# A change to a kernel

A Trainium2 kernel in raw Bass. Each change is traced through the code before it is run; then its result is given, and at the end why.

## The inputs

The reference program's inputs, by name, type and shape:

~~~text
x: float32 [6250, 128]
src: int32 [200000]
dst: int32 [200000]
edge_weight: float32 [200000]
L0_gnn_weight: float32 [3, 128, 128]
L0_gnn_w_ih: float32 [384, 128]
L0_gnn_w_hh: float32 [384, 128]
L0_gnn_b_ih: float32 [384]
L0_gnn_b_hh: float32 [384]
L1_gnn_W0: float32 [128, 128]
L1_gnn_b0: float32 [128]
L1_gnn_W1: float32 [128, 128]
L1_gnn_b1: float32 [128]
L1_gnn_W2: float32 [128, 128]
L1_gnn_b2: float32 [128]
~~~

## The kernel

This version passes the check below. Parts that the changes do not touch are left out, as marked.

~~~python
from contextlib import ExitStack
import concourse.bass as bass
from concourse import mybir
F32 = mybir.dt.float32
I32 = mybir.dt.int32
I16 = mybir.dt.int16
F16 = mybir.dt.float16
BF16 = mybir.dt.bfloat16
ALU = mybir.AluOpType
ACT = mybir.ActivationFunctionType
P = 128
N_NODES = 6250
# ... lines 13 to 22 left out
TILES = -(-N_NODES // P)
NODES = TILES * P
FULL = N_NODES // P
TAIL = N_NODES - FULL * P
GROUPS = 14
GW = NODES // GROUPS
# ... lines 29 to 39 left out
ROW_BUFS = 10
# ... lines 41 to 43 left out
RUNS = len(RUN_LENGTHS)
REST = RUN_PAIRS - (RUNS - 1) * P
assert 2 * REST == P
ROUNDS = sum(RUN_LENGTHS)
# ... lines 48 to 51 left out
WIN = 2
SLOTS = P
SHARE = SLOTS // WIN
OWN = SHARE - 1
LANES = 112
# ... lines 57 to 66 left out
BUFS = 2
UNIT = 4
UNITS = BATCH // UNIT
WPARTS = 3
KINDS = 1 + WPARTS
SPAN = WIN * LANES
STRIP_BATCHES = SUB // WIN // BATCH
STRIPS_PER_GATHER = SPAN // SUB
BATCHES = STRIPS_PER_GATHER * STRIP_BATCHES
# ... lines 76 to 78 left out
PT = TILES // PAIRS
# ... lines 80 to 84 left out
CHUNK = 4
CHUNKS = [(c, min(CHUNK, TILES - c)) for c in range(0, TILES, CHUNK)]
NC = len(CHUNKS)
SECOND_BANKS = [1, 2, 3, 5] * 3 + [1]
THIRD_BANKS = [6, 7, 6, 7, 0, 6, 7, 0, 6, 7, 6, 7, 6]
def gnn_program(nc, x, src, dst, firsts, nodes, edges, edge_weight, gnn_w, w_ih, w_hh, b_ih, b_hh,
                W0, b0, W1, b1, W2, b2, out):
    ctx = ExitStack()
    with ctx:
        def sb(name, shape, dt=F32):
            return ctx.enter_context(nc.sbuf_tensor(name, shape, dt))
        def sem(name):
            return ctx.enter_context(nc.semaphore(name))
# ... lines 98 to 100 left out
        x_keep = nc.dram_tensor("x_keep", [P, NODES], F32).ap()
# ... lines 102 to 108 left out
        xT = sb("xT", [P, NODES])
# ... lines 110 to 113 left out
        Y = sb("Y", [P, TILES, P])
        ring_flat = sb("ring", [P, (WIN * STRIPS_PER_GATHER + 1) * ROW])[:, :]
        ident = sb("ident", [P, P])
# ... lines 117 to 157 left out
        take_now = sb("take_now", [LANES, WIN], I32)
# ... lines 159 to 166 left out
        own_row = sb("own_row", [LANES, WIN, GATHERS], I32)
        own_key = sb("own_key", [LANES, WIN, GATHERS + 1])
        own_lo = sb("own_lo", [LANES, WIN, GATHERS + 1])
# ... lines 170 to 191 left out
        src_r, dst_r = fallback(0, I32), fallback(1, I32)
        w_r, same, both, junk = (fallback(i) for i in range(2, 6))
        tjunk = fallback(6, F32, STRIPS - 1)
        ps = ctx.enter_context(nc.psum_tensor("ps", [P, 8, 512], F32))
# ... lines 196 to 201 stand in the diff
        s_bv = sem("s_bv")
        s_scw = sem("s_scw")
        s_scc = sem("s_scc")
        s_scattered = sem("s_scattered")
        s_slab = [sem(f"s_slab{s}") for s in range(SLABS)]
        s_used = sem("s_used")
        s_setp = sem("s_setp")
        s_warm = sem("s_warm")
        s_pad = sem("s_pad")
        s_xt = sem("s_xt")
# ... lines 212 to 220 left out
        s_keep = sem("s_keep")
# ... lines 222 to 251 left out
        s_leap = sem("s_leap")
# ... lines 253 to 255 left out
        s_take = sem("s_take")
        s_wsrc = sem("s_wsrc")
        s_own = sem("s_own")
        s_key = sem("s_key")
# ... lines 260 to 273 left out
        s_cola = sem("s_cola")
        s_colv = sem("s_colv")
# ... lines 276 to 302 left out
        s_act = sem("s_act")
        s_mark_dve = sem("s_mark_dve")
        s_mark_pool = sem("s_mark_pool")
        s_mark_pe = sem("s_mark_pe")
# ... lines 307 to 313 stand in the diff
        INDEX_STEPS = 3
        OWN_TILES = 4
        COL_STEPS = 2 * WPARTS
        HOT = 2 + WPARTS
# ... lines 318 to 323 stand in the diff
        START = 1
        FREE = 2
        SC = 8
        SC_FIRST = 11
# ... lines 328 to 336 left out
        def y_base(l, per_first):
            return per_first + NC * (l - 1) if l else 0
# ... lines 339 to 349 left out
        y_flat = Y[:, :, :].rearrange("p t f -> p (t f)")
        ROWS = 3
        widths = [ROWS * LANES, 2 * (2 + WPARTS) * LANES, 5 * SLOTS, 2 * 3 * SLOTS, BUFS * BATCH * P // 2,
# ... lines 353 to 355 left out
        transposed, columns, stages, edges_now, hot_lo, hot, near, run_nodes = (shared[:, starts_at[i]:starts_at[i + 1]] for i in range(8))
        transposed = transposed.rearrange("p (k w) -> p k w", k=ROWS)
        columns = columns.bitcast(BF16).rearrange("p (b k w t) -> p b k w t", b=2, k=2 + WPARTS, t=2)
# ... lines 359 to 383 left out
        def stage(i, dt=F32):
            v = stages[0:LANES, i * SLOTS:(i + 1) * SLOTS]
            return v if dt == F32 else v.bitcast(dt)
        key_now, lo_now, int_now, hits, weights_now = range(5)
        def weights_of(par):
            return edges_now[:, par, :, 1:2].rearrange("p e o -> p (e o)")
        def nodes_of(par, d):
            return edges_now[:, par, d * SHARE:d * SHARE + OWN, 2:3].bitcast(I16)[:, :, 0:1].rearrange("p e o -> p (e o)")
# ... lines 392 to 395 left out
        AGG_BANK, COLUMN_BANK, RZ_BANK, IH_BANK = 4, 5, 6, 7
# ... lines 397 to 410 left out
        def tile_cols(t, n=1):
            return slice(t * P, (t + n) * P)
        block = ctx.enter_context(nc.Block())
        @block.sync
# ... lines 415 to 428 stand in the diff
                        n = (first + l) * GROUPS + g
                        for s, (h0, h1) in enumerate(SLAB_TILES):
                            sp.wait_ge(s_used, SLABS * n + s + 1)
# ... lines 432 to 448 left out
            def store_strips(i, weighted):
                for par in range(2):
                    for b in range(STRIPS_PER_GATHER):
# ... lines 452 to 459 left out
                        else:
                            sp.sem_inc(s_sw[STRIPS_PER_GATHER * par + b], 16)
# ... lines 462 to 465 left out
            def spans_done():
# ... lines 467 to 470 left out
                sp.wait_ge(s_bmm, UNITS * (BUFS + BATCHES * GATHERS))
                sp.wait_ge(s_hot, HOT * BATCHES * GATHERS)
                sp.wait_ge(s_colp, GATHERS + 1)
                sp.wait_ge(s_wsrc, 16 * WIN * (GATHERS + 2))
                for buf in range(2):
                    sp.wait_ge(s_near[buf], 16 * ((GATHERS + 4 - buf) // 2))
                sp.wait_ge(s_colv, COL_STEPS * (GATHERS + 1))
                sp.wait_ge(s_keep, 16)
# ... lines 479 to 481 left out
            with sp.If(fits):
# ... lines 483 to 495 left out
                sp.dma_start(resT, x_keep).then_inc(s_kept, 16)
# ... lines 497 to 528 left out
                sp.dma_start(out[FULL * P:N_NODES, :], res_tile(FULL)[0:TAIL, :]).then_inc(s_out, 16)
                sp.wait_ge(s_out, 16 * (PAIRS + 2))
            with sp.Else():
                spans_done()
                sp.wait_ge(s_fgv, START + GV * GATHERS)
                sp.dma_start(xT[:, :], x_keep).then_inc(s_kept, 16)
# ... lines 535 to 549 left out
                sp.wait_ge(s_keep, 16)
                sp.dma_start(resT, x_keep).then_inc(s_kept, 16)
                layer_streams(adj_w, 0, N_LAYERS)
                layer_streams(adj_c, N_LAYERS, N_LAYERS)
                for j, (c, n) in enumerate(CHUNKS):
# ... lines 555 to 558 left out
                    else:
                        sp.dma_start(out[FULL * P:N_NODES, :], out_buf[0:TAIL, FULL, :]).then_inc(s_out, 16)
                sp.wait_ge(s_out, 16 * NC)
        @block.gpsimd
        def _(pool):
# ... lines 564 to 571 left out
            pool.memset(ident[:, :], 0.0).then_inc(s_const, 1)
            pool.memset(earlier[:, :], 1.0).then_inc(s_const, 1)
            pool.wait_ge(s_const, 2)
            pool.affine_select(out=ident[:, :], in_=ident[:, :], compare_op=ALU.not_equal, fill=1.0,
# ... lines 576 to 593 left out
            pool.iota(own_i[:, :, :], pattern=[[1, WIN], [WIN * LANES, GATHERS]], base=0, channel_multiplier=WIN)\
                .then_inc(s_const, 1)
            pool.memset(own_key[:, :, GATHERS:GATHERS + 1], 0.0).then_inc(s_const, 1)
            pool.memset(own_lo[:, :, GATHERS:GATHERS + 1], 0.0).then_inc(s_const, 1)
            def add_own(t, par):
                pool.tensor_copy(stage(weights_now), weights_of(par)).then_inc(s_own, 1)
# ... lines 600 to 606 stand in the diff
                    ins.then_inc(s_index, 1)
                    pool.wait_ge(s_index, INDEX_STEPS * g + made[0])
                    pool.sem_inc(s_mark_pool, 1)
                pool.wait_ge(s_leap, g + 1)
# ... lines 611 to 616 stand in the diff
                pool.indirect_dma_start(out=near[:, buf, :], out_offset=None,
                                        in_=nodes.rearrange("(e o) -> e o", o=1),
                                        in_offset=bass.IndirectOffsetOnAxis(ap=leap_i[:, buf:buf + 1], axis=0))\
                    .then_inc(s_near[buf], 16)
            def take_places(g, buf):
                pool.wait_ge(s_steps, WIN * (g + 1))
                pool.sem_inc(s_mark_pool, 1)
                pool.tensor_scalar(take_now[:, :], steps_in[:, :], leap_start[:, buf:buf + 1], float(N_EDGES - OWN),
                                   ALU.add, ALU.min).then_inc(s_take, 1)
                pool.wait_ge(s_take, g + 1)
                pool.sem_inc(s_mark_pool, 1)
            def gather(par, d):
                pool.indirect_dma_start(out=edges_now[:, par, d * SHARE:d * SHARE + OWN, :].bitcast(I32)
                                        .rearrange("p e k -> p (e k)"), out_offset=None, in_=edges,
                                        in_offset=bass.IndirectOffsetOnAxis(ap=take_now[:, d:d + 1], axis=0))\
                    .then_inc(s_wsrc, 16)
            def make_columns(t, par):
                made = [0]
                def col_step(ins):
                    made[0] += 1
                    ins.then_inc(s_colv, 1)
                    pool.wait_ge(s_colv, COL_STEPS * t + made[0])
                    pool.sem_inc(s_mark_pool, 1)
                pool.wait_ge(s_cola, t + 1)
                pool.sem_inc(s_mark_pool, 1)
                def twice(v):
                    return v.rearrange("p k (w o) -> p k w o", o=1)
                rest = transposed[:, 2:3, :]
                col_step(pool.tensor_copy(columns[:, par, 0:2, :, :],
                                          twice(transposed[:, 0:2, :]).to_broadcast([P, 2, LANES, 2])))
                for p in range(WPARTS):
                    part = columns[:, par, 2 + p:3 + p, :, :]
                    col_step(pool.tensor_copy(part, twice(rest).to_broadcast([P, 1, LANES, 2])))
                    if p < WPARTS - 1:
                        col_step(pool.tensor_tensor(twice(rest), twice(rest), part[:, :, :, 0:1], ALU.subtract))
                assert made[0] == COL_STEPS
            for par in range(2):
# ... lines 654 to 673 stand in the diff
                    pool.wait_ge(s_key, OWN_TILES + KEY_STEPS * (t + 2))
                    pool.wait_ge(s_colp, t + 1)
                    pool.sem_inc(s_mark_pool, 1)
                    add_own(t + 1, 1 - par)
                    take_places(t + 2, par)
                    if isinstance(t, int) and 0 <= t + 2 - (GATHERS - RUN_SPANS) < RUN_SPANS:
# ... lines 680 to 683 left out
                    if isinstance(t, int) and t == GATHERS - 3:
                        pool.dma_start(takes.rearrange("(s p) -> p s", p=LANES), span_take, allow_slow_non_contiguous=True)\
                            .then_inc(s_shuf, 16)
                    if isinstance(t, int) and t == GATHERS - 2:
                        deal_takes()
                    if isinstance(t, int) and t == GATHERS - 1:
                        gather_runs()
                    for d, k in enumerate(FETCH_AT):
                        pool.wait_ge(s_bmm, UNITS * (BUFS + BATCHES * t + k))
                        pool.sem_inc(s_mark_pool, 1)
                        gather(par, d)
                    make_columns(t + 1, 1 - par)
                    near_rows(t + 3, 1 - par)
                    pool.wait_ge(s_bmm, UNITS * (BUFS + BATCHES * t + NEAR_AT))
                    pool.sem_inc(s_mark_pool, 1)
                    gather_near(1 - par)
# ... lines 700 to 722 left out
            for buf in range(2):
                pool.wait_ge(s_near[buf], 16 * ((GATHERS + 4 - buf) // 2))
# ... lines 725 to 748 left out
            with pool.Else():
                pool.wait_ge(s_zero, 16 * 2 * STRIPS)
                with pool.Fori(0, BLOCKS) as b:
                    pool.wait_ge(s_bv, START + BV * (b + 1))
                    pool.sem_inc(s_mark_pool, 1)
# ... lines 754 to 759 left out
                    pool.sem_inc(s_scattered, 1)
        @block.tensor
        def _(pe):
            pe.sem_inc(s_used, SLABS)
            pe.sem_inc(s_used_h, 2 * HALVES)
            pe.sem_inc(s_evac, FREE)
            pe.sem_inc(s_act, FREE)
            pe.sem_inc(s_gate, FREE)
            for s in (s_gv, s_rz, s_n, s_ye, s_ye1, s_bv, s_scattered, s_frz, s_fgv, s_fn, s_fev, s_fgate, s_norm0, s_norm1):
                pe.sem_inc(s, START)
            pe.sem_inc(s_bmm, UNITS * BUFS)
            pe.sem_inc(s_bev, EV * UNITS)
            for s in (*s_sw, *s_sh):
                pe.sem_inc(s, 16)
            pe.sem_inc(s_cent, AHEAD)
            pe.wait_ge(s_const, N_CONST)
            def node_major(layer, w):
                for j, (c, n) in enumerate(CHUNKS):
                    pe.wait_ge(s_ye, START + NC * layer + max(j - 1, 0))
                    for k in range(n):
                        to, xt = ps[:, 6 + j % 2, k * P:(k + 1) * P], xT[:, tile_cols(c + k)]
                        if w is None:
                            mm = pe.transpose(to, xt, ident[:, :])
                        else:
                            mm = pe.matmul(to, xt, w, start=True, stop=True)
                    mm.then_inc(s_yp, 1)
                pe.wait_ge(s_ye, START + NC * layer + NC)
                pe.sem_inc(s_mark_pe, 1)
            def node_chunks(layer, lo, hi, banks):
                for j in range(lo, hi):
                    c, n = CHUNKS[j]
                    users = [i for i in range(j) if banks[i] == banks[j]]
                    if users:
                        pe.wait_ge(s_ye, START + NC * (layer - 1) + users[-1] + 1)
# ... lines 794 to 797 left out
                    for k in range(n):
                        mm = pe.transpose(ps[:, banks[j], k * P:(k + 1) * P], xT[:, tile_cols(c + k)], ident[:, :])
                    mm.then_inc(s_yp, 1)
            def aggregate(n, bank, last=True, slabs=range(SLABS), chunks_of=None, chunks_in_bank=0,
                          skipped=0):
                pe.wait_ge(s_evac, n + 1)
                for s in slabs:
                    h0, h1 = SLAB_TILES[s]
                    pe.wait_ge(s_slab[s], 16 * (n - skipped + 1))
                    for h in range(h0, h1):
                        if chunks_of is not None and (h % CHUNK == 0 or h == h0):
                            pe.wait_ge(s_ye, START + NC * (chunks_of - 1) + max(h // CHUNK + 1, chunks_in_bank))
                        mm = pe.matmul(ps[:, bank, 0:GW], Y[:, h, :], slab(s)[:, :, h - h0, :],
                                       start=(h == 0), stop=(last and h == TILES - 1))
                    mm.then_inc(s_used, 1)
            def gates(n, par, g):
# ... lines 814 to 816 left out
                pe.wait_ge(s_gv, START + GV * (n - 1) + 2 if isinstance(n, int) else START + GV * n)
# ... lines 818 to 822 left out
            def gru_layers(first, layers):
                with pe.Fori(0, layers) as l:
# ... lines 825 to 828 left out
                    pe.sem_inc(s_mark_pe, 1)
# ... lines 830 to 839 left out
            def layer_norm(which):
# ... lines 841 to 848 left out
                for g in range(GROUPS):
                    pe.wait_ge(s_sq, which * GROUPS + g + 1)
                    mm = pe.matmul(ps[:, 2, 0:GW], row_averager[:, GROUPS - 1 - g:GROUPS - 1 - g + P], group(y_flat, g),
                                   start=(g == 0), stop=(g == GROUPS - 1))
                mm.then_inc(s_var, 1)
# ... lines 854 to 859 left out
            def flip_runs(layer, group):
# ... lines 861 to 864 left out
                for d in range(WIN):
                    for run in range(RUNS - 1):
                        lo, hi = max(run * P, q0), min((run + 1) * P, q0 + GW // WIN)
                        if lo < hi:
                            c = d * GW // WIN + lo - q0
                            mm = pe.matmul(ps[:, bank, c:c + hi - lo], run_sums[:, run, d, :], ident[:, lo - run * P:hi - run * P],
                                           start=True, stop=True)
                    if group == GROUPS - 1:
                        c = (d + 1) * GW // WIN - REST
                        for half in range(2):
                            lanes = slice(half * REST, (half + 1) * REST)
                            mm = pe.matmul(ps[:, bank, c:c + REST], run_sums[:, RUNS - 1, d, :], ident[:, lanes],
                                           start=(half == 0), stop=(half == 1))
                mm.then_inc(s_flipr, 1)
# ... lines 879 to 899 left out
            def last_gru_layer():
# ... lines 901 to 911 left out
                for i in range(DENSE // 2):
# ... lines 913 to 921 left out
                    if i < DENSE // 2 - 1:
                        aggregate(n0 + 2 * i + 2, 0, skipped=SKIPPED)
                        if i == 0:
                            pe.wait_ge(s_sc, 9)
                            pe.transpose(ps[:, 7, 0:P], w_row[:, :], ident[:, :]).then_inc(s_bnd, 1)
# ... lines 927 to 937 left out
            def flip_sums(p, banks):
# ... lines 939 to 947 left out
                for bank, (k0, k1) in zip(banks, PAIR_CHUNKS):
                    for k in range(k0, k1):
                        mm = pe.transpose(ps[:, bank, (k - k0) * P:(k - k0 + 1) * P], xT[:, tile_cols(PT * p + k)],
                                          ident[:, :])
                mm.then_inc(s_flip0, 1)
            def first_messages(lo, hi):
                for c in range(lo, hi):
                    p, part = divmod(c, 2)
# ... lines 956 to 969 left out
                    for k in range(k0, k1):
                        mm = pe.matmul(ps[:, bank, (k - k0) * P:(k - k0 + 1) * P], xT[:, tile_cols(PT * p + k)], wcur[:, :],
                                       start=True, stop=True)
                    mm.then_inc(s_yp1, 1)
            def messages(l):
                pe.wait_ge(s_norm0, START + TILES)
                for j, (c, n) in enumerate(CHUNKS):
# ... lines 977 to 979 left out
                    for k in range(n):
                        mm = pe.matmul(ps[:, 2 + j % 6, k * P:(k + 1) * P], xT[:, tile_cols(c + k)],
                                       wT[:, 2 * N_LAYERS + l, :], start=True, stop=True)
                    mm.then_inc(s_yp1, 1)
# ... lines 984 to 987 left out
            def halves_of_group(l, i, par, parts, fresh=False):
                for s in parts:
                    h0, h1 = HALF_TILES[s]
                    pe.wait_ge(s_slab_h[HALVES * par + s], 16 * (PAIRS * l + i + 1))
                    for h in range(h0, h1):
# ... lines 993 to 999 left out
                        for part in (Y_high, Y_low):
                            mm = pe.matmul(ps[:, par, 0:GW], part[:, h, :], counts_slab(par, s)[:, :, h - h0, :],
                                           start=(h == 0 and part is Y_high), stop=(h == TILES - 1 and part is Y_low))
                    mm.then_inc(s_used_h, 1)
# ... lines 1004 to 1006 left out
            def flip_out(p, c):
# ... lines 1008 to 1011 left out
                for k in range(k0, k1):
                    mm = pe.transpose(ps[:, 4 + c, (k - k0) * P:(k - k0 + 1) * P], xT[:, tile_cols(PT * p + k)], ident[:, :])
                mm.then_inc(s_flip1, 1)
# ... lines 1015 to 1046 left out
            def slots_to_partitions(t):
                pe.wait_ge(s_own, OWN_STEPS * (t + 1))
                for kind, v in enumerate((key_now, lo_now, weights_now)):
                    mm = pe.transpose(ps[:, COLUMN_BANK, kind * LANES:(kind + 1) * LANES], stage(v),
                                      ident[0:LANES, 0:LANES])
                mm.then_inc(s_colp, 1)
            def build_unit(n, buf, a):
                pe.wait_ge(s_bev, EV * (UNITS * n + a + 1))
                for w in range(a * UNIT, (a + 1) * UNIT):
                    for part in range(WPARTS):
                        for d in range(WIN):
                            slots = slice(d * SHARE, (d + 1) * SHARE)
                            sums = psum_unit(a)[:, d, :, w % UNIT, :]
                            if part == 0:
                                rhs = hot[slots, buf, w, 0:2, 0:TILES]
                            else:
                                rhs = hot[slots, buf, w, 1 + part, 0:TILES]
                                sums = sums[:, 1, :]
                            mm = pe.matmul(sums, hot_lo[slots, buf, w, :], rhs,
                                           start=(part == 0), stop=(part == WPARTS - 1))
                mm.then_inc(s_bmm, 1)
            def add_tiles(slot, lo, hi):
                for h in range(lo, hi):
                    mm = pe.matmul(ps[:, AGG_BANK, 0:SPAN], Y[:, h, :],
                                   strip_w[:, bass.ds(slot, 1), :, h, :].rearrange("p o b c -> p (o b) c"),
                                   start=(h == 0), stop=(h == TILES - 1))
                    if h == TILES - 1:
                        mm.then_inc(s_fagg, 1)
            def fused_gates(n):
                xg = xT[:, bass.ds(n * SPAN, SPAN)]
                pe.wait_ge(s_fev, START + n + 1)
                pe.wait_ge(s_frz, START + 2 * n)
                pe.wait_ge(s_fgv, START + GV * n)
                for c in range(2):
                    half = ps[:, RZ_BANK, c * SPAN:(c + 1) * SPAN]
                    pe.matmul(half, wT[:, c, :], agg_span, start=True, stop=False)
# ... lines 1083 to 1092 stand in the diff
                        fused_gates(n_gates)
                    pe.wait_ge(s_hot, HOT * (n + 1))
                    for a in range(UNITS):
                        build_unit(n, k % BUFS, a)
                    if k == FIRST_BATCH:
                        pe.wait_ge(s_fev, t)
                        pe.wait_ge(s_bev, EV * UNITS * (1 + BATCHES * t))
                    if k >= FIRST_BATCH:
                        lo, hi = (TILES * (k + e - FIRST_BATCH) // (BATCHES - FIRST_BATCH) for e in range(2))
                        add_tiles(slot, lo, hi)
            pe.wait_ge(s_in, 16 * N_IN)
            for j in range(12):
# ... lines 1105 to 1132 stand in the diff
            pe.wait_ge(s_fev, GATHERS)
            pe.wait_ge(s_bev, EV * UNITS * (1 + BATCHES * GATHERS))
            add_tiles(0, 0, SH)
            fused_gates(GATHERS - 2)
            pe.wait_ge(s_cola, GATHERS + 1)
            pe.wait_ge(s_found, 3)
            pe.matmul(ps[0:1, COLUMN_BANK, 0:1], covered[:, 0:1], ones[0:LANES, :], start=True, stop=False)
            pe.matmul(ps[0:1, COLUMN_BANK, 0:1], covered[:, 1:2], ones[0:LANES, :], start=False, stop=False)
# ... lines 1141 to 1148 left out
            with pe.Else():
# ... lines 1150 to 1167 left out
                for j, (c, n) in enumerate(CHUNKS):
# ... lines 1169 to 1171 left out
                    for k in range(n):
                        mm = pe.transpose(ps[:, 4 + j % 4, k * P:(k + 1) * P], xT[:, tile_cols(c + k)], ident[:, :])
                    mm.then_inc(s_outp, 1)
        @block.scalar
        def _(act):
            for t, b in ((bih, b_ih), (bhh, b_hh)):
                for c in range(3):
                    act.dma_start(t[:, c:c + 1], b[c * P:(c + 1) * P].rearrange("(p o) -> p o", o=1))\
                       .then_inc(s_in, 16)
            for k, b in enumerate((b0, b1, b2)):
                act.dma_start(bg[:, k:k + 1], b.rearrange("(p o) -> p o", o=1)).then_inc(s_in, 16)
            act.wait_ge(s_const, N_CONST)
            act.activation(warm[:, :], eps_t[:, :], ACT.Sigmoid).then_inc(s_warm, 1)
            def evac(n, par, skipped=0):
                act.wait_ge(s_used, SLABS * (n - skipped + 2))
                act.wait_ge(s_gate, n + 1)
                act.activation(by_unit(aggS[par]), natural(ps[:, par, 0:GW]), ACT.Copy).then_inc(s_evac, 1)
            def evac_runs(layer, group):
# ... lines 1190 to 1192 left out
                act.activation(aggS[bank].rearrange("p (w d) -> p d w", d=WIN),
                               ps[:, bank, 0:GW].rearrange("p (d w) -> p d w", d=WIN), ACT.Copy).then_inc(s_evac, 1)
            def keep_rows(layer):
                act.wait_ge(s_ye, START + NC * (layer + 1))
                act.dma_start(y_rows.rearrange("(p t) f -> p t f", t=TILES), Y[:, :, :]).then_inc(s_rows, 16)
# ... lines 1198 to 1211 left out
            def take_chunks(layer, lo, hi, banks):
                for j in range(lo, hi):
                    c, n = CHUNKS[j]
                    act.wait_ge(s_yp, NC * (layer - 1) + j + 1)
# ... lines 1216 to 1232 left out
            def layer_norm(which):
                with act.Fori(0, GROUPS) as g:
                    act.wait_ge(s_cent, AHEAD + which * GROUPS + g + 1)
                    act.activation(group(y_flat, g), group(xT, g), ACT.Square).then_inc(s_sq, 1)
# ... lines 1237 to 1248 left out
            def first_highs(lo, hi):
                for c in range(lo, hi):
                    p, part = divmod(c, 2)
# ... lines 1252 to 1376 left out
            def take_columns(t):
                act.wait_ge(s_colp, t + 1)
                act.activation(transposed, ps[:, COLUMN_BANK, 0:ROWS * LANES].rearrange("p (k w) -> p k w", k=ROWS), ACT.Copy)\
                   .then_inc(s_cola, 1)
            def fused_evac(n):
                act.wait_ge(s_fagg, n + 1)
                act.wait_ge(s_fgate, START + n)
                act.activation(by_unit(agg_span), natural(ps[:, AGG_BANK, 0:SPAN]), ACT.Copy).then_inc(s_fev, 1)
            def fused_sigmoids(n):
                act.wait_ge(s_fgate, START + n + 1)
                act.wait_ge(s_fgv, START + GV * n)
                for c, to in enumerate((r_t, z_t)):
                    act.activation(to[:, 0:SPAN], ps[:, RZ_BANK, c * SPAN:(c + 1) * SPAN], ACT.Sigmoid,
                                   bias=brz[:, c:c + 1]).then_inc(s_frz, 1)
            def fused_tanh(n):
                act.wait_ge(s_fgv, START + GV * n + 2)
# ... lines 1393 to 1402 stand in the diff
                        act.wait_ge(s_colv, COL_STEPS * (t + 1))
                        take_columns(t + 1)
                    if n_gates is not None and k == RZ_AT:
# ... lines 1406 to 1408 left out
                    n = BATCHES * t + k
                    b, part = divmod(k, STRIP_BATCHES)
                    if part == 0:
                        act.wait_ge(s_sh[b], 16 * (t + 1))
                        act.wait_ge(s_sw[STRIPS_PER_GATHER * par + b], 16 * (use + 1))
                    for a in range(UNITS):
                        act.wait_ge(s_bmm, UNITS * (BUFS + n) + a + 1)
                        c0 = (part * UNITS + a) * UNIT * WIN
                        for kind, strip in enumerate((strip_h[:, b, :, :], strip_w[:, 1 - par, b, :, :])):
                            act.activation(strip[:, :, c0:c0 + UNIT * WIN].rearrange("p h (d j) -> p d h j", d=WIN),
                                           psum_unit(a)[:, :, kind, :, :].rearrange("p d j h -> p d h j"), ACT.Copy)\
                               .then_inc(s_bev, 1)
            def tiles_of(bank, lo, hi):
                return ps[:, bank, lo * P:hi * P].rearrange("p (c f) -> p c f", f=P)
# ... lines 1423 to 1429 stand in the diff
            for l, bank in enumerate((3, 6, 7)):
                act.wait_ge(s_mp, l + 1)
                if l:
# ... lines 1433 to 1444 stand in the diff
            with act.Fori(0, GATHERS // 2 - 1) as i:
                for par in range(2):
                    evac_span(2 * i + 2 + par, par, i + 1, 2 * i + par)
# ... lines 1448 to 1457 left out
            with act.Else():
# ... lines 1459 to 1462 left out
                with act.Fori(0, GROUPS) as g:
                    act.wait_ge(s_norm, g + 1)
                    act.activation(group(resT, g), group(xT, g), ACT.Copy).then_inc(s_res, 1)
                act.wait_ge(s_res, GROUPS)
                with act.Fori(0, N_LAYERS) as l:
                    act.wait_ge(s_cur, 2 * (l + 1))
                    with act.Fori(0, GROUPS // 2) as i:
                        for par in range(2):
                            g = 2 * i + par
                            act.wait_ge(s_agg, l * GROUPS + g + 1)
                            act.activation(by_unit(xT[:, bass.ds(g * GW, GW)]), natural(ps[:, par, 0:GW]), ACT.Relu, bias=bcur[:, 0:1])\
# ... lines 1474 to 1481 left out
        def _(dve):
            dve.memset(Y[:, FULL, :], 0.0).then_inc(s_pad, 1)
            def take_node_major(layer):
                for j, (c, n) in enumerate(CHUNKS):
                    dve.wait_ge(s_yp, NC * layer + j + 1)
# ... lines 1487 to 1497 left out
            def blend(n, g):
                xg = xT[:, bass.ds(g * GW, GW)]
                dve.wait_ge(s_n, START + n + 1)
                dve.tensor_tensor(xg, xg, n_t, ALU.subtract).then_inc(s_gv, 1)
# ... lines 1502 to 1529 left out
            def add_rows(layer, slot, part=range(SLOT_NEXT)):
                first = rounds_by(slot)
                for i in range(first + part.start, min(first + part.stop, rounds_by(slot + 1))):
                    run = min(i // RUN, RUNS - 1)
                    r = i - RUN_STARTS[run]
                    buf, done = i % ROW_BUFS, WIN * (ROUNDS * layer + i)
                    dve.wait_ge(s_row[buf], 16 * (len(range(buf, ROUNDS, ROW_BUFS)) * layer + i // ROW_BUFS + 1))
# ... lines 1537 to 1553 left out
            def layer_norm(which):
                with dve.Fori(0, GROUPS) as g:
                    dve.tensor_tensor(group(xT, g), group(xT, g), group(resT, g), ALU.add).then_inc(s_sum, 1)
# ... lines 1557 to 1564 left out
                for g in range(GROUPS):
                    dve.wait_ge(s_spread, which * GROUPS + g + 1)
                    dve.tensor_tensor(group(xT, g), group(xT, g), ps[:, g % 4, 0:GW], ALU.mult).then_inc(s_norm, 1)
            def one(t):
                return t.rearrange("p o f -> p (o f)")
            def sc_step(l, k, ins):
                ins.then_inc(s_sc, 1)
# ... lines 1572 to 1594 left out
            def statistics(p, banks):
                dve.wait_ge(s_flip0, p + 1)
                dve.wait_ge(s_norm0, START + PT * p)
                dve.sem_inc(s_mark_dve, 1)
# ... lines 1599 to 1602 left out
                dve.sem_inc(s_mark_dve, 1)
# ... lines 1604 to 1613 left out
            def blend_and_sum(n, g):
                blend(n, g)
                dve.wait_ge(s_gv, START + GV * (n + 1))
                dve.tensor_tensor(group(xT, g), group(xT, g), group(resT, g), ALU.add).then_inc(s_sum0, 1)
            def first_lows(lo, hi):
                for c in range(lo, hi):
                    p, part = divmod(c, 2)
                    k0, k1 = PAIR_CHUNKS[part]
                    dve.wait_ge(s_yh, PT * p + k1)
                    for k in range(k0, k1):
                        t = PT * p + k
                        dve.scalar_tensor_tensor(out=Y_low[:, t, :], in0=ps[:, Y_BANKS[c], (k - k0) * P:(k - k0 + 1) * P],
                                                 scalar=scales[:, t:t + 1], in1=Y_high[:, t, :], op0=ALU.mult,
                                                 op1=ALU.subtract).then_inc(s_ye1, 1)
# ... lines 1628 to 1662 left out
            def finish(p, c):
# ... lines 1664 to 1670 left out
                dve.sem_inc(s_mark_dve, 1)
# ... lines 1672 to 1674 left out
                dve.sem_inc(s_mark_dve, 1)
# ... lines 1676 to 1682 left out
            def count_layers():
                for l in range(N_LAYERS):
                    if l:
# ... lines 1686 to 1691 left out
                        for j, (c, n) in enumerate(CHUNKS):
                            dve.wait_ge(s_yh, y_base(l, TILES) + j + 1)
                            dve.scalar_tensor_tensor(out=Y_low[:, c:c + n, :],
                                                     in0=ps[:, 2 + j % 6, 0:n * P].rearrange("p (t f) -> p t f", f=P),
                                                     scalar=scale[:, 0:1].bitcast(F32), in1=Y_high[:, c:c + n, :],
                                                     op0=ALU.mult, op1=ALU.subtract).then_inc(s_ye1, 1)
                    if l < N_LAYERS - 1:
                        with dve.Fori(0, GROUPS) as g:
                            dve.wait_ge(s_act, FREE + l * GROUPS + g + 1)
                            dve.sem_inc(s_mark, 1)
                            dve.tensor_reduce(x_tops[:, bass.ds(g, 1)], group(xT, g), mybir.AxisListType.X, ALU.max)\
# ... lines 1703 to 1712 left out
                       .then_inc(s_norm1, 1)
            def by_share(v):
                return v.rearrange("p (d e) -> p d e", e=SHARE)
            def count_leaps(g):
# ... lines 1717 to 1723 stand in the diff
            def count_steps(g, buf, use):
# ... lines 1725 to 1731 stand in the diff
                    dve.tensor_scalar(counted[:, 0:REACH], near[:, buf, :], bases[:, d, bass.ds(g, 1)], 0.0, ALU.is_lt,
                                      ALU.add, accum_out=steps_in[:, d:d + 1]).then_inc(s_steps, 1)
            def make_keys(t, par):
                made = [OWN_TILES]
                def key_step(ins):
                    made[0] += 1
                    ins.then_inc(s_key, 1)
                    dve.wait_ge(s_key, KEY_STEPS * t + made[0])
                def gathered(v):
                    return by_share(v)[:, :, 0:OWN]
                dve.wait_ge(s_wsrc, 16 * WIN * (t + 1))
                for d in range(WIN):
                    key_step(dve.tensor_scalar(by_share(stage(hits))[:, d, 0:OWN], nodes_of(par, d), bases[:, d, bass.ds(t, 1)],
                                               0.0, ALU.is_equal, ALU.add, accum_out=found[:, d, bass.ds(t, 1)]))
                key_step(dve.tensor_scalar(stage(int_now, I32), sources_of(par), 7, None, ALU.logical_shift_right))
                key_step(dve.scalar_tensor_tensor(out=gathered(stage(key_now)), in0=gathered(stage(hits)),
                                                  scalar=float(-FOREIGN), in1=gathered(stage(int_now, I32)),
                                                  op0=ALU.mult, op1=ALU.add))
# ... lines 1750 to 1755 stand in the diff
                dve.wait_ge(s_fn, START + n)
                dve.wait_ge(s_frz, START + 2 * n + 1)
                dve.scalar_tensor_tensor(out=t, in0=ps[:, IH_BANK, SPAN:2 * SPAN], scalar=bhh[:, 2:3], in1=r,
                                         op0=ALU.add, op1=ALU.mult).then_inc(s_fgv, 1)
# ... lines 1760 to 1762 left out
            def fused_blend(n):
                xg = xT[:, bass.ds(n * SPAN, SPAN)]
                dve.wait_ge(s_fn, START + n + 1)
                dve.tensor_tensor(xg, xg, n_t[:, 0:SPAN], ALU.subtract).then_inc(s_fgv, 1)
# ... lines 1767 to 1771 left out
            def hot_span(t, par, use, n_gates):
                dve.wait_ge(s_colv, COL_STEPS * (t + 1))
                for k in range(BATCHES):
# ... lines 1775 to 1779 left out
                    if k == LEAPS_AT:
                        count_leaps(t + 3)
# ... lines 1782 to 1785 left out
                    n = BATCHES * t + k
                    buf = k % BUFS
                    dve.wait_ge(s_bmm, UNITS * (n + 1))
                    dve.tensor_tensor(in_pairs(hot[:, buf, :, 0, :]), every_window(iota_key, WIDE),
                                      values(par, 0, k, WIDE), ALU.is_equal).then_inc(s_hot, 1)
                    dve.tensor_tensor(in_pairs(hot_lo[:, buf, :, :]), every_window(iota_lo, P),
                                      values(par, 1, k, P), ALU.is_equal).then_inc(s_hot, 1)
                    dve.wait_ge(s_hot, HOT * n + 1)
                    for part in range(WPARTS):
                        dve.tensor_tensor(in_pairs(hot[:, buf, :, 1 + part, :]), in_pairs(hot[:, buf, :, 0, :]),
                                          values(par, 2 + part, k, WIDE), ALU.mult).then_inc(s_hot, 1)
            dve.wait_ge(s_bases, 1)
            dve.wait_ge(s_first, 16)
            count_leaps(0)
            dve.wait_ge(s_const, N_CONST)
            real = slice(0, GATHERS)
            dve.tensor_scalar(own_tile[:, :, :], own_i[:, :, :], 7, None, ALU.logical_shift_right).then_inc(s_key, 1)
            dve.tensor_scalar(own_row[:, :, :], own_i[:, :, :], P - 1, None, ALU.bitwise_and).then_inc(s_key, 1)
            dve.wait_ge(s_key, 2)
# ... lines 1805 to 1814 stand in the diff
            dve.tensor_tensor(brz[:, :], bih[:, 0:2], bhh[:, 0:2], ALU.add).then_inc(s_brz, 1)
            dve.wait_ge(s_keep, 16)
            with dve.Fori(0, GATHERS // 2 - 1) as i:
                for par in range(2):
                    hot_span(2 * i + 2 + par, par, i + 1, 2 * i + par)
            dve.wait_ge(s_key, OWN_TILES + KEY_STEPS * (GATHERS + 1))
# ... lines 1821 to 1851 left out
            with dve.Else():
# ... lines 1853 to 1857 left out
                with dve.Fori(0, BLOCKS) as b:
# ... lines 1859 to 1862 left out
                    def step(ins):
                        done[0] += 1
                        ins.then_inc(s_bv, 1)
# ... lines 1866 to 1899 left out
                    dve.sem_inc(s_mark_dve, 1)
# ... lines 1901 to 1934 left out
~~~

## The check

Each version is built for the chip and then run in the instruction-level simulator with its race detector on. The run must end, and the outputs must be finite and agree with the reference within bounds. A version can fail by a data race, a semaphore race, a deadlock, NaN or inf, wrong values, a read of memory that it has not written, or a refusal by the build. The simulator fills memory that was never written with NaN and refuses most reads of bytes that still belong to an earlier tile.

## Change 1, to the kernel above

~~~diff
--- before.py
+++ after.py
@@ -196,6 +196,7 @@
         s_bases = sem("s_bases")
         s_const = sem("s_const")
         s_in = sem("s_in")
+        s_xin = sem("s_xin")
         s_zfill = sem("s_zfill")
         s_zero = sem("s_zero")
         s_ld = [sem(f"s_ld{i}") for i in range(5)]
@@ -307,7 +308,7 @@
         GV = 5
         EV = 2
         BV = 23
-        N_IN = 17
+        N_IN = 15
         N_CONST = 16
         AHEAD = 2
         KEY_STEPS = 6
@@ -318,6 +319,7 @@
         KEYS_AT, STEPS_AT, LEAPS_AT = 2, 4, 10
         TRANSPOSE_AT = 8
         FETCH_AT = 6, 9
+        X_AT = 7
         NEAR_AT = 12
         OWN_STEPS = 3
         RZ_AT, MIX_AT, TANH_AT, BLEND_AT = 2, 5, 5, 8
@@ -415,14 +417,15 @@
         def _(sp):
             sp.dma_start(firsts_s[:, :], firsts.rearrange("(o b) -> o b", o=1).to_broadcast([LANES, LEAPS]))\
               .then_inc(s_first, 16)
-            sp.wait_ge(s_pad, 1)
-            sp.dma_start(Y[:, 0:FULL, :], x[0:FULL * P, :].rearrange("(t p) f -> p t f", p=P)).then_inc(s_in, 16)
-            sp.dma_start(Y[0:TAIL, FULL, :], x[FULL * P:N_NODES, :]).then_inc(s_in, 16)
             sp.dma_start(gru_raw[:, 0:3, :], w_ih.rearrange("(c p) f -> p c f", p=P)).then_inc(s_in, 16)
             sp.dma_start(gru_raw[:, 3:6, :], w_hh.rearrange("(c p) f -> p c f", p=P)).then_inc(s_in, 16)
             for k, w in enumerate((W0, W1, W2)):
                 sp.dma_start(w_raw[:, k, :], w).then_inc(s_in, 16)
             sp.dma_start(gw[:, :, :], gnn_w.rearrange("l i o -> i l o")).then_inc(s_in, 16)
+            sp.wait_ge(s_wsrc, 2 * 16 * WIN)
+            sp.wait_ge(s_pad, 1)
+            sp.dma_start(Y[:, 0:FULL, :], x[0:FULL * P, :].rearrange("(t p) f -> p t f", p=P)).then_inc(s_xin, 16)
+            sp.dma_start(Y[0:TAIL, FULL, :], x[FULL * P:N_NODES, :]).then_inc(s_xin, 16)
             def layer_streams(adj, first, layers):
                 with sp.Fori(0, layers) as l:
                     with sp.Fori(0, GROUPS) as g:
@@ -600,7 +603,7 @@
                 for to, own in ((key_now, own_key), (lo_now, own_lo)):
                     slots = stage(to).rearrange("p (d e) -> p d e", e=SHARE)[:, :, OWN:SHARE]
                     pool.tensor_copy(slots, own[:, :, bass.ds(t, 1)]).then_inc(s_own, 1)
-            def near_rows(g, buf):
+            def near_rows(g, buf, fetch=False):
                 made = [0]
                 def index_step(ins):
                     made[0] += 1
@@ -611,6 +614,8 @@
                 pool.sem_inc(s_mark_pool, 1)
                 index_step(pool.tensor_scalar(leap_f[:, :], n_leaps[:, :], -1.0, float(LAST_LEAP), ALU.add, ALU.min))
                 index_step(pool.tensor_scalar(leap_i[:, buf:buf + 1], leap_f[:, :], 0.0, float(LEAP), ALU.max, ALU.mult))
+                if fetch:
+                    gather_near(buf)
                 index_step(pool.tensor_scalar(leap_start[:, buf:buf + 1], leap_f[:, :], 0.0, float(LEAP), ALU.max, ALU.mult))
                 assert made[0] == INDEX_STEPS
             def gather_near(buf):
@@ -654,20 +659,12 @@
                 pool.memset(edges_now[:, par, :, :], 0.0).then_inc(s_zero_hot, 1)
             pool.wait_ge(s_zero_hot, 2)
             for g in range(2):
-                near_rows(g, g)
-                gather_near(g)
-            take_places(0, 0)
-            for d in range(WIN):
-                gather(0, d)
-            near_rows(2, 0)
-            gather_near(0)
-            pool.wait_ge(s_key, OWN_TILES + KEY_STEPS)
-            pool.sem_inc(s_mark_pool, 1)
-            add_own(0, 0)
-            take_places(1, 1)
-            gather(1, 0)
-            make_columns(0, 0)
-            gather(1, 1)
+                near_rows(g, g, fetch=True)
+            for g in range(2):
+                take_places(g, g)
+                for d in range(WIN):
+                    gather(g, d)
+            near_rows(2, 0, fetch=True)
             def prepare_spans(i):
                 for par in range(2):
                     t = 2 * i + par
@@ -1083,10 +1080,21 @@
                     pe.matmul(half, wT[:, 3 + c, :], xg, start=False, stop=True)
                 pe.matmul(ps[:, IH_BANK, 0:SPAN], wT[:, 2, :], agg_span, start=True, stop=True)
                 pe.matmul(ps[:, IH_BANK, SPAN:2 * SPAN], wT[:, 5, :], xg, start=True, stop=True).then_inc(s_fgate, 1)
+            def turn_inputs(j):
+                c, n = CHUNKS[j]
+                if j == 0:
+                    pe.wait_ge(s_xin, 32)
+                if j >= 2:
+                    pe.wait_ge(s_xt, j - 1)
+                for h in range(c, c + n):
+                    mm = pe.transpose(ps[:, 6 + j % 2, (h - c) * P:(h - c + 1) * P], Y[:, h, :], ident[:, :])
+                mm.then_inc(s_setp, 1)
             def build_span(t, slot, n_gates):
                 pe.wait_ge(s_cola, t + 1)
                 for k in range(BATCHES):
                     n = BATCHES * t + k
+                    if isinstance(t, int) and n - X_AT < NC:
+                        turn_inputs(n - X_AT)
                     if k == TRANSPOSE_AT:
                         slots_to_partitions(t + 1)
                     if k == GATES_AT and n_gates is not None:
@@ -1105,28 +1113,23 @@
                 raw = (gru_raw, w_raw, gw)[max(0, j // 3 - 1)][:, j if j < 6 else j % 3, :]
                 mm = pe.transpose(ps[:, j // 4, (j % 4) * P:(j % 4 + 1) * P], raw, ident[:, :])
             mm.then_inc(s_wtp, 1)
-            slots_to_partitions(0)
             pe.wait_ge(s_wt, 2)
             for l, bank in enumerate((3, 6, 7)):
                 pe.matmul(ps[:, bank, 0:3 * P], gw_turned[:, l, :], ih_turned, start=True, stop=True).then_inc(s_mp, 1)
+            slots_to_partitions(0)
             pe.wait_ge(s_wt, 5)
             pe.wait_ge(s_me, N_LAYERS)
             pe.wait_ge(s_cola, 1)
             for k in range(BATCHES):
-                if k < NC:
-                    c, n = CHUNKS[k]
-                    if k >= 2:
-                        pe.wait_ge(s_xt, k - 1)
-                    for h in range(c, c + n):
-                        mm = pe.transpose(ps[:, 6 + k % 2, (h - c) * P:(h - c + 1) * P], Y[:, h, :], ident[:, :])
-                    mm.then_inc(s_setp, 1)
+                if k >= X_AT:
+                    turn_inputs(k - X_AT)
                 if k == TRANSPOSE_AT:
                     slots_to_partitions(1)
                 pe.wait_ge(s_hot, HOT * (k + 1))
                 for a in range(UNITS):
                     build_unit(k, k % BUFS, a)
+            build_span(1, 1, None)
             pe.wait_ge(s_xt, NC)
-            build_span(1, 1, None)
             with pe.Fori(0, GATHERS // 2 - 1) as i:
                 with pe.Fori(0, 2) as slot:
                     build_span(2 * i + slot + 2, slot, 2 * i + slot)
@@ -1393,10 +1396,15 @@
                 act.activation(n_t[:, 0:SPAN], t_t[:, 0:SPAN], ACT.Tanh).then_inc(s_fn, 1)
             def evac_span(t, par, use, n_gates):
                 for k in range(BATCHES):
-                    if isinstance(t, int) and t == 0 and k < NC:
-                        c, n = CHUNKS[k]
-                        act.wait_ge(s_setp, k + 1)
-                        act.activation(xT[:, tile_cols(c, n)], ps[:, 6 + k % 2, 0:n * P], ACT.Copy).then_inc(s_xt, 1)
+                    if isinstance(t, int):
+                        j = BATCHES * t + k - X_AT
+                        if 0 <= j < NC:
+                            c, n = CHUNKS[j]
+                            act.wait_ge(s_setp, j + 1)
+                            act.activation(xT[:, tile_cols(c, n)], ps[:, 6 + j % 2, 0:n * P], ACT.Copy).then_inc(s_xt, 1)
+                        if j == NC:
+                            act.wait_ge(s_xt, NC)
+                            act.dma_start(x_keep, xT[:, :]).then_inc(s_keep, 16)
                     if n_gates is not None and k == 0:
                         fused_evac(n_gates)
                     if k == TRANSPOSE_AT:
@@ -1423,7 +1431,6 @@
             act.wait_ge(s_wtp, 1)
             act.activation(ih_turned, ps[:, 0, 0:3 * P], ACT.Copy).then_inc(s_wt, 1)
             act.activation(gw_turned, tiles_of(2, 1, 4), ACT.Copy).then_inc(s_wt, 1)
-            take_columns(0)
             act.activation(wT[:, 3:4, :], tiles_of(0, 3, 4), ACT.Copy).then_inc(s_wt, 1)
             act.activation(wT[:, 4:8, :], tiles_of(1, 0, 4), ACT.Copy).then_inc(s_wt, 1)
             act.activation(wT[:, 8:9, :], tiles_of(2, 0, 1), ACT.Copy).then_inc(s_wt, 1)
@@ -1433,12 +1440,11 @@
                     act.activation(m_later[:, l - 1, :], ps[:, bank, 0:3 * P], ACT.Copy).then_inc(s_me, 1)
                 else:
                     act.activation(wT[:, 0:3, :], tiles_of(bank, 0, 3), ACT.Copy).then_inc(s_me, 1)
+            take_columns(0)
             act.wait_ge(s_me, N_LAYERS)
             act.dma_start(m_keep[0], wT[:, 0:3, :].rearrange("p c f -> p (c f)")).then_inc(s_mkept, 16)
             act.dma_start(m_keep[1:N_LAYERS].rearrange("l p f -> p l f"), m_later).then_inc(s_mkept, 16)
             evac_span(0, 0, 0, None)
-            act.wait_ge(s_xt, NC)
-            act.dma_start(x_keep, xT[:, :]).then_inc(s_keep, 16)
             evac_span(1, 1, 0, None)
             act.wait_ge(s_brz, 1)
             act.wait_ge(s_mkept, 32)
@@ -1717,7 +1723,7 @@
                 if not isinstance(g, int) or g:
                     dve.wait_ge(s_index, INDEX_STEPS * g)
                     dve.wait_ge(s_leap, g)
-                if not isinstance(g, int) or g > 2:
+                if not isinstance(g, int) or g >= 2:
                     dve.wait_ge(s_steps, WIN * g)
                 dve.tensor_scalar(counted[:, :], firsts_s[:, :], bases[:, 0, bass.ds(g, 1)], 0.0, ALU.is_lt, ALU.add,
                                   accum_out=n_leaps[:, :]).then_inc(s_leap, 1)
@@ -1725,7 +1731,7 @@
                 dve.wait_ge(s_near[buf], 16 * (use + 1))
                 if not isinstance(g, int) or g:
                     dve.wait_ge(s_take, g)
-                dve.wait_ge(s_leap, max(g, 2) + 1 if isinstance(g, int) else g + 1)
+                dve.wait_ge(s_leap, max(g, 1) + 1 if isinstance(g, int) else g + 1)
                 for d in range(WIN):
                     if not isinstance(g, int) or g or d:
                         dve.wait_ge(s_steps, WIN * g + d)
@@ -1750,6 +1756,29 @@
                 key_step(dve.tensor_scalar(stage(int_now, I32), sources_of(par), P - 1, None, ALU.bitwise_and))
                 key_step(dve.tensor_copy(stage(lo_now), stage(int_now, I32)))
                 assert made[0] == OWN_TILES + KEY_STEPS
+            def first_own():
+                dve.tensor_copy(stage(weights_now), weights_of(0)).then_inc(s_own, 1)
+                for to, own in ((key_now, own_key), (lo_now, own_lo)):
+                    slots = by_share(stage(to))[:, :, OWN:SHARE]
+                    dve.tensor_copy(slots, own[:, :, 0:1]).then_inc(s_own, 1)
+            def first_columns():
+                made = [0]
+                def col_step(ins):
+                    made[0] += 1
+                    ins.then_inc(s_colv, 1)
+                    dve.wait_ge(s_colv, made[0])
+                def twice(v):
+                    return v.rearrange("p k (w o) -> p k w o", o=1)
+                dve.wait_ge(s_cola, 1)
+                rest = transposed[:, 2:3, :]
+                col_step(dve.tensor_copy(columns[:, 0, 0:2, :, :],
+                                         twice(transposed[:, 0:2, :]).to_broadcast([P, 2, LANES, 2])))
+                for p in range(WPARTS):
+                    part = columns[:, 0, 2 + p:3 + p, :, :]
+                    col_step(dve.tensor_copy(part, twice(rest).to_broadcast([P, 1, LANES, 2])))
+                    if p < WPARTS - 1:
+                        col_step(dve.tensor_tensor(twice(rest), twice(rest), part[:, :, :, 0:1], ALU.subtract))
+                assert made[0] == COL_STEPS
             def fused_mix(n):
                 r, t = r_t[:, 0:SPAN], t_t[:, 0:SPAN]
                 dve.wait_ge(s_fgate, START + n + 1)
@@ -1805,10 +1834,12 @@
             dve.tensor_scalar(own_key[:, :, real], own_tile[:, :, :], float(-FOREIGN), None, ALU.add).then_inc(s_key, 1)
             dve.tensor_copy(own_lo[:, :, real], own_row[:, :, :]).then_inc(s_key, 1)
             count_leaps(1)
-            count_leaps(2)
             count_steps(0, 0, 0)
             count_steps(1, 1, 0)
+            count_leaps(2)
             make_keys(0, 0)
+            first_own()
+            first_columns()
             hot_span(0, 0, 0, None)
             hot_span(1, 1, 0, None)
             dve.wait_ge(s_wtp, 1)
~~~

### Trace

1. Hunks in order.
 - `s_xin` is added, and `N_IN` goes from 17 to 15. `X_AT = 7` is added.
 - SP loads the weights first, then waits `s_wsrc` 64 and `s_pad` 1, and loads x into `Y` on `s_xin`.
 - `near_rows` gains `fetch`, which issues the near gather between index steps 2 and 3.
 - The Pool prologue becomes near rows 0 and 1, then places and gathers for spans 0 and 1, then near rows 2. The old `s_key` wait, `add_own(0, 0)` and `make_columns(0, 0)` leave.
 - PE gets `turn_inputs` (banks 6 and 7, `s_setp`, `s_xt`), spread over spans 0 and 1; `slots_to_partitions(0)` moves after the products.
 - ACT's `evac_span` evacuates with the shifted index and stores `x_keep` at j == NC; `take_columns(0)` moves later.
 - DVE changes the `count_leaps` and `count_steps` thresholds, gains `first_own` and `first_columns`, and moves `count_leaps(2)`.

2. Does `N_IN` agree? SP: w_ih, w_hh, three W and gnn_w give 6. ACT: 6 GRU bias columns and 3 b give 9. The total is 15, and x now counts on `s_xin`, whose wait is 32 for two loads. That agrees.

3. Do the leap and step counters close without a cycle? `count_leaps(0)` gives `s_leap` 1. `near_rows(0)` waits 1 and makes `s_index` 3. `count_leaps(1)` waits `s_index` 3 and gives `s_leap` 2. `near_rows(1)` follows, to `s_index` 6. `count_steps(0,0,0)` waits `s_near[0]` 16 and `s_leap` max(0,1)+1 = 2, and gives `s_steps` 2. `take_places(0,0)` waits 2 and gives `s_take` 1. `count_steps(1,1,0)` waits `s_take` 1 and gives `s_steps` 4. `take_places(1,1)` and `count_leaps(2)` both wait 4; `near_rows(2,0)` waits `s_leap` 3. Every wait has an earlier source, so there is no cycle here.

4. Is the second use of `near[:,0]`, `leap_i[:,0]` and `leap_start[:,0]` safe? `near_rows(2,0)` starts after `s_leap` 3, hence after `s_steps` 4, after the read of near 0, after `s_near[0]` 16. `leap_start[:,0]` was read by `take_places(0,0)`, which waited for its own `s_take`. The two early near gathers have separate semaphores, and the third follows the first's wait. This part is ordered.

5. Who orders the four edge gathers? The Pool now runs
 `for g in range(2): take_places(g, g)` / `for d in range(WIN): gather(g, d)`.
 Each gather adds 16 to the one semaphore `s_wsrc`. Between gather(0,1) and gather(1,0) stands only `take_places(1,1)`, which waits `s_steps` 4 and `s_take` 2. `s_steps` 4 comes from `count_steps(1,1,0)`, which waits `s_near[1]`, `s_take` 1, `s_leap` 2 and `s_steps`; none of these depends on `s_wsrc`. So all four gathers can be in flight at once.

6. What waits on that semaphore? `make_keys(0,0)` on DVE has `dve.wait_ge(s_wsrc, 16 * WIN * (t + 1))` = 32. It comes after `count_steps(1,1,0)` and `count_leaps(2)`, neither of which waits for a gather. The total can reach 64, so 32 can be made of part of span 0's increments and part of span 1's, for example 20 + 12.
 The Trainium skill's DMA page says that a DMA's increment is up to sixteen independent engine completions, and that with two DMAs in flight on one semaphore a wait can pass before the first has fully landed. It asks for one semaphore per in-flight slot, and orders nothing across the engines.
 In the removed block the line `pool.wait_ge(s_key, OWN_TILES + KEY_STEPS)` stood before gather(1,0). It waited for `make_keys(0,0)`, which itself had passed `s_wsrc` 32, so only gathers (0,0) and (0,1) could supply that count. Nothing replaces this. `make_keys` then reads `nodes_of(0, d)` and `sources_of(0)`, and `first_own` reads `weights_of(0)`, possibly before they land.

7. Is the same fault present in the steady state? For t = 0, gather(0, d) of span 2 waits `s_bmm` and comes after `pool.wait_ge(s_key, OWN_TILES + KEY_STEPS * (t + 2))`. That needs `make_keys(1,1)`, which has passed `s_wsrc` 64. A middle trip behaves alike. Only the prologue is exposed. SP's wait for 64 is sound: span 2's gathers come after `make_keys(1,1)` has seen 64.

8. `take_now` is a second victim. gather(0,d) takes its offsets from `take_now[:, d:d + 1]`, and `take_places(1,1)` rewrites `take_now[:, :]` without any wait on gather 0's completion. Formerly the same `s_key` wait covered it. If the offsets are read when the Pool generates descriptors, issue order may cover this; the Trainium skill does not state when offsets are read. It is a possible data race, less sure than step 6.

9. Do the moved first own rows and columns hold? `first_own` adds 3 to `s_own`; `slots_to_partitions(0)` waits `OWN_STEPS` = 3. `own_key` was written on DVE before `make_keys`, whose waits on `s_key` pass 4. `first_columns` waits `s_cola` 1 and steps `s_colv` to 6; the Pool's `make_columns(1,1)` waits `s_cola` 2, and `take_columns(1)` waits `s_colv` 6, so the two writers of `s_colv` are ordered. ACT reaches `take_columns(0)` after the `s_mp` work, which needs only weights, so no cycle appears.

10. Banks 6 and 7: NC = 13, so j = 0..12 at n = 7..19. The definition of BATCH is left out; the old loop needed BATCHES of at least 13, so n = 20 (j == NC) falls in span 1 at the latest. Chunk j reuses its bank after `s_xt` j - 1, which is chunk j - 2's evacuation. The products on 6 and 7 end with `s_me` 3, awaited by PE before the loop. `fused_gates` begins in the `Fori`, after `s_xt` NC. `Y` is read by `add_tiles` in span 1 after PE has passed `s_xin` 32. These places hold.

11. Weighing: the shared `s_wsrc` in step 6 is a structural fault on every schedule, since no edge orders gathers (1,0) and (1,1) after the wait for 32. The `take_now` rewrite is earlier in time but less certain to be counted; stale key reads would be a consequence of step 6. The forecast is a semaphore race on `s_wsrc` at `make_keys(0, 0)`, with a data race on `take_now` or `edges_now` as the alternative.

Verdict before the run: it fails with a semaphore race (chance of passing: 10 in 100).

### Result

The version failed with a data race.

~~~text
RaceCondition: Single-core race (core 0)
WRITE(take_now) without proper synchronization with prior op READ(take_now) that updates s_wsrc to 16, but this WRITE only waited on s_wsrc >= 0.
Prior Instruction I-854 :  PL DMACopy out=[dt.int32@shared_set+2096:[[8960, 112], [1, 189]]] in=[dt.int32@in_edges_set:[[3, 200000], [1, 3]], dt.int32@take_now_set:[[2, 112], [1, 1]], R[Pool_last_index_852]] queue=qPoolDynamic mode=Copy oob_is_err=True cce_op=AluOpType.bypass single_packet=False ant_dge_precooked=False  update:S[s_wsrc]+=16
Current Instruction I-860 :  PL TensorScalarPtr out=[dt.int32@take_now_set:[[2, 112], [1, 2]]] in=[dt.float32@steps_in_set:[[2, 112], [1, 2]], dt.float32@leap_start_set+1:[[2, 112], [1, 1]], 199937] op0=AluOpType.add reverse0=False op1=AluOpType.min reverse1=False apply_transpose=False is_tensor_scalar_addr=False is_scalar_tensor_tensor=False is_tensor_tensor_scan=False negate_second_output=False  update:S[s_take]++1
~~~

## Trying a fix

Step 8 found this race. I-854 is gather(0, 0), reading `take_now` and taking `s_wsrc` to 16; I-860 is `take_places(1, 1)`, rewriting it after `s_wsrc` 0. Waiting for 32 before that rewrite covers both gathers and also mends step 6's shared count.

~~~diff
--- before.py
+++ after.py
@@ -662,4 +662,7 @@
                 near_rows(g, g, fetch=True)
             for g in range(2):
+                if g:
+                    pool.wait_ge(s_wsrc, 16 * WIN)
+                    pool.sem_inc(s_mark_pool, 1)
                 take_places(g, g)
                 for d in range(WIN):
~~~

Only gathers (0, 0) and (0, 1) can supply the 32, so `take_now` is free before its rewrite. Gathers (1, 0) and (1, 1) then follow the increments that `make_keys(0, 0)` counts. No cycle arises, because both gathers are already issued and wait for nothing later. The remaining risk is a hidden second fault in the moved DVE columns, the bank 6 and 7 turns or left-out lines of `hot_span`. Chance of passing: 77 in 100.

The patched version passed the check.

The run confirms that the wait for 32 orders the `take_now` rewrite; the patched version was not run on a chip. It cures the fault, and it leaves only one pair of gathers able to supply the 32. It gives up the overlap of the two pairs and also holds back `near_rows(2, 0, fetch=True)`. That call needs no edge gather, so it could stand before the wait, an order this run did not test. The forecast's remaining risks did not show.

## Why change 1 failed

A DMA's read of its offset tile ends, for the checker, at the DMA's semaphore update, so a rewrite of that tile must be ordered after that update; the rule comes from the message. Before the change, `pool.wait_ge(s_key, OWN_TILES + KEY_STEPS)` protected `take_now` through `make_keys(0, 0)`.

On a chip the harm is unclear. The Trainium skill has Q7 cores build these descriptors and says consecutive Pool instructions are no barrier between cores, so an overwrite is conceivable.

The trace in hindsight. Step 8 had the reported pair, then softened it with "issue order may cover this" and called it "possible". The printed steady state shows the wait that the code itself pays: `take_places(t + 2, par)` follows an `s_key` wait that needs `make_keys`, and so the `s_wsrc` increments of both earlier gathers. The first rewrite in the prologue had no such wait.

Step 11 ranked step 6 above it, although its own text puts the rewrite "earlier in time": `take_places(1, 1)` is issued before `gather(1, 0)`. The verdict therefore named a semaphore race where the message reports a data race. Step 6's shared count, 32 out of a possible 64, is a sound suspicion by the Trainium skill's DMA page, but the message does not report it. The patched version removes both faults with one wait, so its pass does not tell whether the check would have reported step 6 alone.

To carry over. When a Pool prologue is reordered so that an offset tile is rewritten, find the wait on the semaphore of the indirect DMA that last read that tile; a removed wait on another engine's step may have been carrying it.
